# A change to a kernel

A Trainium2 kernel in raw Bass. Each change is traced through the code before it is run; then its result is given, and at the end why.

## The inputs

From the reference program:

~~~python
kernel_name = 'mk_adaln_d1_jaxref_r4_20a058'
_drawn_inputs = setup_inputs
def setup_inputs(seed: int=0):
    np.random.seed(seed)
    _w = jnp.asarray
    def _L0_attn_setup():
        import jax, jax.numpy as jnp
        import numpy as np
        EPS = 1e-06
        key = jax.random.key(seed)
        ks = jax.random.split(key, 8)
        B, S, D = (4, 512, 256)
        sc = 1.0 / np.sqrt(D)
        return {'x_seq': jax.random.normal(ks[0], (B, S, D), jnp.float32), 'Wq': jax.random.normal(ks[1], (D, D), jnp.float32) * sc, 'bq': jax.random.normal(ks[2], (D,), jnp.float32) * 0.01, 'Wk': jax.random.normal(ks[3], (D, D), jnp.float32) * sc, 'bk': jax.random.normal(ks[4], (D,), jnp.float32) * 0.01, 'Wv': jax.random.normal(ks[5], (D, D), jnp.float32) * sc, 'bv': jax.random.normal(ks[6], (D,), jnp.float32) * 0.01, 'gamma': jnp.float32(0.9)}
    _L0_attn_in = _L0_attn_setup()
    def _L0_ffn_setup():
        import jax, jax.numpy as jnp
        import numpy as np
        D_MODEL, D_FF, N_EXP = (256, 1024, 8)
        key = jax.random.key(seed)
        ks = jax.random.split(key, 8)
        s = lambda fan_in: 1.0 / np.sqrt(fan_in)
        x = jax.random.normal(ks[0], (4, 512, D_MODEL), dtype=jnp.float32)
        Wr = jax.random.uniform(ks[1], (N_EXP, D_MODEL), jnp.float32, -s(D_MODEL), s(D_MODEL))
        br = jax.random.uniform(ks[2], (N_EXP,), jnp.float32, -s(D_MODEL), s(D_MODEL))
        W1 = jax.random.uniform(ks[3], (N_EXP, D_FF, D_MODEL), jnp.float32, -s(D_MODEL), s(D_MODEL))
        b1 = jax.random.uniform(ks[4], (N_EXP, D_FF), jnp.float32, -s(D_MODEL), s(D_MODEL))
        W2 = jax.random.uniform(ks[5], (N_EXP, D_MODEL, D_FF), jnp.float32, -s(D_FF), s(D_FF))
        b2 = jax.random.uniform(ks[6], (N_EXP, D_MODEL), jnp.float32, -s(D_FF), s(D_FF))
        return {'x': x, 'Wr': Wr, 'br': br, 'W1': W1, 'b1': b1, 'W2': W2, 'b2': b2}
    _L0_ffn_in = _L0_ffn_setup()
    _L0_c = _w((lambda *s: np.random.randn(*s).astype(np.float32) * 0.05)(2, 256))
    _L0_wmod = _w((lambda *s: np.random.randn(*s).astype(np.float32) * 0.05)(256, 6 * 256) * 256 ** (-0.5))
    _d = {'L0_attn_x_seq': _L0_attn_in['x_seq'], 'L0_attn_Wq': _L0_attn_in['Wq'], 'L0_attn_bq': _L0_attn_in['bq'], 'L0_attn_Wk': _L0_attn_in['Wk'], 'L0_attn_bk': _L0_attn_in['bk'], 'L0_attn_Wv': _L0_attn_in['Wv'], 'L0_attn_bv': _L0_attn_in['bv'], 'L0_attn_gamma': _L0_attn_in['gamma'], 'L0_ffn_Wr': _L0_ffn_in['Wr'], 'L0_ffn_br': _L0_ffn_in['br'], 'L0_ffn_W1': _L0_ffn_in['W1'], 'L0_ffn_b1': _L0_ffn_in['b1'], 'L0_ffn_W2': _L0_ffn_in['W2'], 'L0_ffn_b2': _L0_ffn_in['b2'], 'L0_c': _L0_c, 'L0_wmod': _L0_wmod}
    _x0 = _d['L0_attn_x_seq']
    _d['L0_attn_x_seq'] = jax.random.normal(jax.random.fold_in(jax.random.key(seed), 1), (2, 2048, 256), dtype=_x0.dtype)
    del _x0
    return _d
def setup_inputs(seed=0):
    import zlib
    import numpy as np
    out = dict(_drawn_inputs(seed))
    spreads = {}
    factors = {'L0_attn_Wq': 5.674,
     'L0_attn_bq': 8.0,
     'L0_attn_Wk': 4.985,
     'L0_attn_bk': 8.0,
     'L0_attn_bv': 8.0,
     'L0_ffn_br': 3.467,
     'L0_ffn_b1': 8.0,
     'L0_ffn_b2': 8.0}
    for name, (base, spread) in spreads.items():
        noise = np.random.default_rng([zlib.crc32(name.encode()), seed]).standard_normal(out[name].shape)
        drawn = base * np.exp(spread * noise) if base else spread * noise
        out[name] = jnp.asarray(drawn.astype(out[name].dtype))
    for name, factor in factors.items():
        out[name] = (out[name] * factor).astype(out[name].dtype)
    return out
~~~

## The kernel

This version passes the check below. Parts that the changes do not touch are left out, as marked.

~~~python
from contextlib import ExitStack
import numpy as np
import concourse.bass as bass
from concourse import mybir
F32 = mybir.dt.float32
F16 = mybir.dt.float16
I32 = mybir.dt.int32
ALU = mybir.AluOpType
ACT = mybir.ActivationFunctionType
AX_X, AX_XY = mybir.AxisListType.X, mybir.AxisListType.XY
P = 128
B, S, D = 2, 2048, 256
DK = D // P
NE, F = 8, 1024
FK = F // P
NTOK = B * S
NCH = NTOK // P
NT = NCH + NE - 1
DZ = D + 1
LN_EPS, DEN_EPS = 1e-5, 1e-6
INIT = B * (DK + 1) + 3
LOAD, STATS, NORM, XPOSE, PROJ, SCORE, ATTEND, NORM2, XPOSE2, LOGIT = -6, -3, -2, -1, 0, 1, 2, 3, 4, 5
COLS = {}
_at = 0
for _name, _n in (("ident", P), ("before", P), ("ones", P), ("slot_no", P), ("tile_no", NT), ("weight8", NE),
                  ("bounds", NCH), ("chunk_less", NCH), ("lane", 1)):
    COLS[_name] = (_at, _at + _n)
    _at += _n
NCONST = _at
NM = 2 * NE
MW = DK * F
TOP = 14
EXPONENT = 0x7F800000
EXP_ONE = 1 << 23
HID_SCALE = 2.0 ** -23
def constants():
    p = np.arange(P)
    c = np.zeros((P, NCONST), np.float32)
    def put(name, value):
        a, b = COLS[name]
        c[:, a:b] = value
    put("ident", np.eye(P))
    put("before", p[:, None] < p[None, :])
    put("ones", 1.0)
    put("slot_no", p[None, :])
    put("tile_no", np.arange(NT)[None, :])
    put("weight8", NE - np.arange(NE)[None, :])
    put("bounds", (P * np.arange(NCH))[None, :])
    n = np.arange(NCH)
    put("chunk_less", ((n % B) * (S // P) + n // B - NTOK // P)[None, :])
    put("lane", p[:, None])
    return c
def need(eng, sem, count):
    if isinstance(count, int) and count <= 0:
        return
    eng.wait_ge(sem, count)
def slots(eng, unroll, first, loop, last, slot):
    for k in range(first, loop[0]):
        for u in range(unroll):
            slot(k, u)
    if loop[1] > loop[0]:
        with eng.Fori(loop[0], loop[1], 1) as k:
            for u in range(unroll):
                slot(k, u)
    for k in range(loop[1], last + 1):
        for u in range(unroll):
            slot(k, u)
def item(k, u, lag, unroll, count):
    q, r = divmod(u - lag, unroll)
    g = k + q
    n = g * unroll + r
    if isinstance(n, int) and not 0 <= n < count:
        return None
    return n, g, r
ATT = (B, -3, (4, 13), 18)
ATT_S = (B, -3, (4, 4), 18)
FFN = (4, -1, (2, 9), 9)
MAX, HI, LO = 0, 1, 2
PIECES, STAGES = 4, 4
def build(nc, x, wqkv, bqk, bvb, gamma, wr, brb, w_raw, b1, b2b, c_t, wmod, consts, out):
    rows = nc.dram_tensor("token_rows", [NTOK, 2 * D], F32, kind="Internal").ap()
    mods = nc.dram_tensor("mod_rows", [1, B * 4 * D], F32, kind="Internal").ap()
    with ExitStack() as ctx:
        def sb(name, shape, dt=F32):
            return ctx.enter_context(nc.sbuf_tensor(name, shape, dt))
        def sem(name):
            return ctx.enter_context(nc.semaphore(name))
        bank = {n: ctx.enter_context(nc.psum_tensor(f"ps_{n}", [P, 512], F32))
                for n in ("o", "kv0", "kv1", "qk", "va", "x", "h", "k")}
        w = sb("w", [P, NM + 1, 2, MW], F16)
        w_scale = sb("w_scale", [P, NM])
        w_unscale = sb("w_unscale", [P, NM])
        w_floor = sb("w_floor", [P, NM])
        cst = sb("cst", [P, NCONST])
        wqkv_sb = sb("wqkv_sb", [P, 3, DK, D])
        bqk_sb = sb("bqk_sb", [P, 2, DK])
        bv_sb = sb("bv_sb", [P, D])
        wr_sb = sb("wr_sb", [P, DK, NE])
        br_sb = sb("br_sb", [P, NE])
        b1_sb = sb("b1_sb", [P, NE, FK])
        b2_sb = sb("b2_sb", [P, NE, D])
        mod_t = sb("mod_t", [P, 2 * DK, B])
        mod_rows_sb = sb("mod_rows_sb", [P, B, 4, D])
        gate_a, shift_b, scale_b, gate_b = (mod_rows_sb[:, :, i, :] for i in range(4))
        logits = sb("logits", [P, NCH, NE])
        power = sb("power", [P, P])
        decay = sb("decay", [P, P])
        slot_token = sb("slot_token", [P, NT], I32)
        slot_late = sb("slot_late", [P, NT])
        slot_early = sb("slot_early", [P, NT])
        tile_matrix = sb("tile_matrix", [P, NT], I32)
        arena = sb("arena", [P, 9216])
        at = [0]
        def cut(*shape):
            n = int(np.prod(shape))
            v = arena[:, at[0]:at[0] + n]
            at[0] += n
            assert at[0] <= 9216, at
            if len(shape) == 2:
                v = v.rearrange("p (a b) -> p a b", a=shape[0])
            if len(shape) == 3:
                v = v.rearrange("p (a b c) -> p a b c", a=shape[0], b=shape[1])
            return v
        x_sb = cut(B, 4, D)
        xn1 = cut(B, D)
        h_t = cut(B, DK, P)
        q_t = cut(B, DK, P)
        k_t = cut(B, DK, P)
        qg_t = cut(B, DK, P)
        kg = cut(B, D)
        v_ext = cut(B, DZ + 1)
        att = cut(B, P)
        x1_sb = cut(B, D)
# ... lines 134 to 157 left out
        hid_parts = hid_s.bitcast(F16).rearrange("p r (i f t) -> p r i f t", i=2, f=FK)
        w1_now = w[:, NM]
        scale_now = sb("scale_now", [P, 4, 2])
        spare = w[:, 10:13].rearrange("p m i c -> p (m i c)").bitcast(F32)
# ... lines 162 to 181 left out
        def con(name):
            a, b = COLS[name]
            return cst[:, a:b]
# ... lines 185 to 222 left out
        (s_idx, s_prep, s_preps, s_tx, s_tt, s_hp, s_ha, s_hd, s_hx, s_hta, s_htd, s_y, s_ys, s_done) = map(sem, (
            "index_copied", "tile_constants_ready", "tile_constants_step", "tokens_transposed", "tok_t_ready",
            "hidden_done", "hidden_ready_act", "hidden_ready_dve", "hidden_transposed", "hid_t_ready_act",
            "hid_t_ready_dve", "y_done", "y_step", "rows_done"))
        scratch = arena[:, 4 * 2 * D:9216]
        chosen16 = scratch[:, 384:512].bitcast(F16)
        in_tile = scratch[:, 2112:2112 + NCH * NT].bitcast(F16).rearrange("p (n i t) -> p n i t", i=2, t=NT)
        hot_tile = scratch[:, 3392:3392 + NCH * NT // 2].bitcast(F16).rearrange("p (n t) -> p n t", t=NT)
        in_slot = scratch[:, 4096:4096 + NCH * P // 2].bitcast(F16).rearrange("p (n s) -> p n s", s=P)
        block = ctx.enter_context(nc.Block())
        def att_item(k, u, lag):
            return item(k, u, lag, B, NCH)
        def ffn_item(k, u, lag):
            return item(k, u, lag, FFN[0], NT)
        def alone(eng, *waits):
            for w, c in waits:
                need(eng, w, c)
                eng.sem_inc(s_marks, 1)
        def matrix_at(k, lag):
            m = k - lag
            return m if not isinstance(m, int) or 0 <= m < NM else None
        def landing(m):
            return (m + STAGES - 1 - (NM - 1) % STAGES) % STAGES + NM + 1 - STAGES
        def piece(v, i):
            return v[:, i * (MW // PIECES):(i + 1) * (MW // PIECES)]
        def raw_piece(m, i):
            return piece(raw_w[:, bass.ds(landing(m), 1), :].rearrange("p a c -> p (a c)"), i)
        def part_piece(m, part, i):
            return piece(w[:, bass.ds(m, 1), part, :].rearrange("p a c -> p (a c)"), i)
        def load_matrix(eng, m):
            alone(eng, (s_wraw, 16 * m), (s_wlo, m - STAGES + 1))
            eng.dma_start(raw_w[:, bass.ds(landing(m), 1), :].rearrange("p a c -> p (a c)"),
                          w_raw[bass.ds(m, 1)].rearrange("a p c -> p (a c)")).then_inc(s_wraw, 16)
        def token_row(g, r):
            return r * S + g * P
        @block.sync
        def _(sp):
            sp.dma_start(c_sb, c_t).then_inc(s_c, 16)
            def slot(k, u):
                if it := att_item(k, u, LOAD):
                    n, g, r = it
                    alone(sp, (s_x[r], g * 16), (s_x1, n - 7))
                    sp.dma_start(x_sb[:, r, bass.ds(g % 4, 1), :].rearrange("p a d -> p (a d)"),
                                 x[bass.ds(token_row(g, r), P), :]).then_inc(s_x[r], 16)
                    if isinstance(n, int) and n == 0:
                        sp.dma_start(cst[:], consts).then_inc(s_const, 16)
                    if isinstance(n, int) and n == 1:
                        sp.dma_start(wqkv_sb[:], wqkv).then_inc(s_wqkv, 16)
                        sp.dma_start(bqk_sb[:], bqk).then_inc(s_wqkv, 16)
                        sp.dma_start(bv_sb[:], bvb).then_inc(s_misc, 16)
                        sp.dma_start(wr_sb[:], wr).then_inc(s_misc, 16)
                        sp.dma_start(br_sb[:], brb).then_inc(s_misc, 16)
                        sp.dma_start(b1_sb[:], b1).then_inc(s_misc, 16)
                if u == 1 and isinstance(k, int) and -2 <= k < STAGES - 2:
                    load_matrix(sp, k + 2)
                if u == 0 and (not isinstance(k, int) or STAGES - 1 <= k < NM - 1):
                    load_matrix(sp, k + 1)
                if it := att_item(k, u, ATTEND):
                    n, g, r = it
                    alone(sp, (s_sx[r], g * 16), (s_x1, n + 1))
                    sp.dma_start(rows[bass.ds(token_row(g, r), P), 0:D], x1_sb[:, r, :]).then_inc(s_sx[r], 16)
                if isinstance(k, int) and k in (-1, 0) and u == 1:
                    i, (a, b) = k + 2, ((0, D), (D, 4 * D))[k + 1]
                    sp.wait_ge(s_modb_ready, i)
                    if i == 2:
                        sp.wait_ge(s_modl, 16)
                    sp.dma_start(mods.rearrange("a (b m) -> (a b) m", b=B)[:, a:b], mod2_sb[:, a:b]).then_inc(s_modd, 16)
                    sp.wait_ge(s_modd, 16 * i)
                    sp.dma_start(mod_rows_sb[:].rearrange("p b m d -> p b (m d)")[:, :, a:b],
                                 mods.rearrange("a (b m) -> a b m", b=B)[:, :, a:b].to_broadcast([P, B, b - a])
                                 ).then_inc(s_modl, 16)
                if isinstance(k, int) and (k, u) == (1, 0):
                    sp.dma_start(b2_sb[:], b2b).then_inc(s_b2, 16)
                if it := att_item(k, u, NORM2):
                    n, g, r = it
                    alone(sp, (s_sh[r], g * 16), (s_h2, n + 1))
                    sp.dma_start(rows[bass.ds(token_row(g, r), P), D:2 * D], h2[:, r, :]).then_inc(s_sh[r], 16)
            slots(sp, *ATT, slot)
        @block.gpsimd
        def _(pool):
            for b in range(B):
                for k in range(DK):
                    pool.memset(state[:, b, k, :], 0.0).then_inc(s_init, 1)
                pool.memset(v_ext[:, b, D:DZ], 1.0).then_inc(s_init, 1)
            def inverse_deviation(n, r, s_mv, mv, rs, s_step, s_free, s_ready):
                pool.wait_ge(s_mv, n + 1)
                need(pool, s_free, n - 1)
                pool.tensor_tensor(rs[:, r, 0:1], mv[:, r, 1:2], fixed[:, 1:2], ALU.add).then_inc(s_step, 1)
                pool.wait_ge(s_step, 3 * n + 1)
                pool.tensor_tensor(rs[:, r, 1:2], rs[:, r, 0:1], fixed[:, 0:1], ALU.pow).then_inc(s_step, 1)
                pool.wait_ge(s_step, 3 * n + 2)
                pool.tensor_tensor(rs[:, r, 3:4], mv[:, r, 0:1], rs[:, r, 1:2], ALU.mult).then_inc(s_step, 1)
                pool.wait_ge(s_step, 3 * n + 3)
                pool.tensor_tensor(rs[:, r, 2:3], rs[:, r, 3:4], fixed[:, 2:3], ALU.mult).then_inc(s_ready, 1)
            for i, value in enumerate((-0.5, LN_EPS, -1.0)):
                pool.memset(fixed[:, i:i + 1], value).then_inc(s_init, 1)
            pool.wait_ge(s_init, INIT)
            def slot(k, u):
                if it := att_item(k, u, NORM):
                    n, g, r = it
                    inverse_deviation(n, r, s_mv1, mv1, rs1, s_rs1s, s_xn1, s_rs1)
                if it := att_item(k, u, NORM2):
                    n, g, r = it
                    inverse_deviation(n, r, s_mv2, mv2, rs2, s_rs2s, s_xn2, s_rs2)
                    if isinstance(n, int) and n == 0:
                        pool.wait_ge(s_modl, 32)
                    pool.wait_ge(s_xn2, n + 1)
                    need(pool, s_h2x, n - 1)
                    need(pool, s_sh[r], 16 * g)
                    pool.tensor_tensor(xn2[:, r, :], xn2[:, r, :], scale_b[:, r, :], ALU.mult).then_inc(s_h2s, 1)
                    pool.wait_ge(s_h2s, n + 1)
                    pool.tensor_tensor(h2[:, r, :], xn2[:, r, :], shift_b[:, r, :], ALU.add).then_inc(s_h2, 1)
                if isinstance(k, int) and (k, u) == (1, 0):
                    pool.wait_ge(s_bound, 1)
                    pool.partition_all_reduce(b1_all, b1_max, P, bass.bass_isa.ReduceOp.max).then_inc(s_bmax, 1)
                    pool.wait_ge(s_xmost, 1)
                    pool.partition_all_reduce(x_all, x_most[:, 0:2], P, bass.bass_isa.ReduceOp.max).then_inc(s_xall, 1)
                if u == 0 and (m := matrix_at(k, MAX + 1)) is not None:
                    alone(pool, (s_wboth, m + 1))
                    pool.partition_all_reduce(all_max, lane_max, P, bass.bass_isa.ReduceOp.max).then_inc(s_wmax, 1)
                if it := att_item(k, u, PROJ):
                    n, g, r = it
                    if isinstance(n, int) and n == 0:
                        pool.wait_ge(s_decay, 1)
                    pool.wait_ge(s_q, n + 1)
                    need(pool, s_o, n - 1)
                    pool.tensor_tensor(qg_t[:, r], q_t[:, r],
                                       power[:].unsqueeze(1).to_broadcast([P, DK, P]),
                                       ALU.mult).then_inc(s_qg, 1)
            slots(pool, *ATT, slot)
            for b in range(B):
                pool.wait_ge(s_sx[b], 16 * (NCH // B))
                pool.wait_ge(s_sh[b], 16 * (NCH // B))
            pool.wait_ge(s_x1, NCH)
            pool.memset(tok, 0.0).then_inc(s_idx, 1)
            pool.wait_ge(s_idx, 1)
            pool.wait_ge(s_routed, 1)
            def slot(k, u):
                if it := ffn_item(k, u, -1):
                    n, g, r = it
                    pool.wait_ge(s_gpart, n + 1)
                    need(pool, s_done, n - 3)
                    pool.tensor_tensor(gate_now[:, r, :], gate_part[:, r % 2, 0, :], gate_part[:, r % 2, 1, :],
                                       ALU.add).then_inc(s_gate, 1)
                if it := ffn_item(k, u, 1):
                    n, g, r = it
                    landed = 16 * (2 * g + r // 2)
                    need(pool, s_out[r % 2], landed)
                    pool.tensor_copy(idx_out[:, r % 2:r % 2 + 1], slot_token[:, bass.ds(n, 1)]).then_inc(s_preps, 1)
                    pool.wait_ge(s_ys, 2 * n + 2)
                    pool.tensor_tensor(done_rows[:, r % 2, :], done_rows[:, r % 2, :], tok[:, r, 0:D],
                                       ALU.add).then_inc(s_done, 1)
                    alone(pool, (s_preps, n + 1), (s_done, n + 1))
                    pool.indirect_dma_start(out, bass.IndirectOffsetOnAxis(idx_out[:, r % 2:r % 2 + 1], 0),
                                            done_rows[:, r % 2, :], None, bounds_check=NTOK - 1,
                                            oob_is_err=False).then_inc(s_out[r % 2], 16)
                if it := ffn_item(k, u, -3):
                    n, g, r = it
                    need(pool, s_done, n - 3)
                    pool.tensor_copy(idx_in[:, r:r + 1], slot_token[:, bass.ds(n, 1)]).then_inc(s_idx, 1)
                    alone(pool, (s_idx, n + 2), (s_in[r], 16 * g))
                    pool.indirect_dma_start(tok[:, r, :], None, rows,
                                            bass.IndirectOffsetOnAxis(idx_in[:, r:r + 1], 0),
                                            bounds_check=NTOK - 1, oob_is_err=False).then_inc(s_in[r], 16)
                    m = pool.value_load(tile_matrix[0:1, bass.ds(n, 1)], min_val=0, max_val=NM - 2)
                    b1_of = b1_sb[:].rearrange("p e (a f) -> p (e a) f", a=2)[:, bass.ds(m, 2), :]
                    pool.tensor_tensor(b1_now[:, r, :], b1_of.rearrange("p a f -> p (a f)"),
                                       w_scale[:, bass.ds(m, 1)].to_broadcast([P, FK]), ALU.mult).then_inc(s_prep, 1)
# ... lines 391 to 400 left out
        def _(act):
# ... lines 402 to 406 left out
            def hi_piece(k, u, j):
                if (m := matrix_at(k, HI + 1 - u)) is not None:
                    i = 2 * (1 - u) + j
                    if i == 0:
                        act.wait_ge(s_wscale, m + 1)
                        if isinstance(m, int) and m > NM - STAGES:
                            act.wait_ge(s_wlo, m)
                    act.activation(part_piece(m, 0, i), raw_piece(m, i), ACT.Copy,
                                   scale=w_scale[:, bass.ds(m, 1)]).then_inc(s_whi, 1)
            def slot(k, u):
# ... lines 417 to 448 left out
                if it := att_item(k, u, XPOSE):
                    n, g, r = it
                    act.wait_ge(s_xt, n + 1)
                    if isinstance(n, int) and n == 0:
                        act.wait_ge(s_modt_ready, 1)
                    need(act, s_vp, n - 1)
# ... lines 455 to 467 left out
            def hidden(n, r, h):
                act.wait_ge(s_hp, 2 * n + h + 1)
                act.wait_ge(s_ready, n + 1)
                need(act, s_hlo, 2 * n + h - 1)
                for f in range(4 * h, 4 * h + 4):
                    last = act.activation(hid[:, f, :], bank[("qk", "va")[h]][:, (f % 4) * P:(f % 4 + 1) * P],
                                          ACT.Relu, bias=b1_now[:, r, f:f + 1], scale=HID_SCALE)
                last.then_inc(s_ha, 1)
            def hidden_hi(n, r, h):
                act.wait_ge(s_ha, 2 * n + h + 1)
                need(act, s_y, n - 1)
                act.activation(hid_parts[:, r % 2, 0, 4 * h:4 * h + 4, :], hid[:, 4 * h:4 * h + 4, :],
                               ACT.Copy).then_inc(s_hhi, 1)
            def slot(k, u):
                if it := ffn_item(k, u, -1):
                    n, g, r = it
                    if isinstance(n, int) and n == 0:
                        act.wait_ge(s_routed, 1)
                    need(act, s_gate, n - 1)
# ... lines 487 to 504 left out
        def _(dve):
            steps = [0]
            def step(ins):
                steps[0] += 1
                ins.then_inc(s_setup, 1)
                dve.wait_ge(s_setup, steps[0])
# ... lines 511 to 516 left out
            def powers():
                dve.wait_ge(s_const, 16)
                dve.wait_ge(s_gamma, 16)
                step(dve.tensor_tensor_scan(decay[:], gamma_sb.to_broadcast([P, P]), con("ident"), 0.0,
                                            ALU.mult, ALU.add))
                dve.tensor_tensor_scan(power[:], gamma_sb.to_broadcast([P, P]), con("ones"), 1.0,
                                       ALU.mult, ALU.mult).then_inc(s_decay, 1)
                dve.wait_ge(s_decay, 1)
            def first_stats(k, u):
                if it := att_item(k, u, STATS):
                    n, g, r = it
                    dve.wait_ge(s_x[r], 16 * (g + 1))
                    dve.bn_stats(st1[:, r, :], x_sb[:, r, g % 4, :]).then_inc(s_st1, 1)
            def first_mean_var(k, u):
                if it := att_item(k, u, STATS):
                    n, g, r = it
                    need(dve, s_rs1, n - 1)
                    dve.wait_ge(s_st1, n + 1)
                    dve.bn_aggr(mv1[:, r, :], st1[:, r, :]).then_inc(s_mv1, 1)
            def mod_widths():
                dve.wait_ge(s_modt, 1)
                m = bank["k"][:, 0:4 * B].rearrange("p (m b) -> p m b", b=B)
                dve.tensor_copy(mod_t[:, 0:DK, :], m[:, 0:DK, :])
                dve.tensor_scalar(mod_t[:, DK:2 * DK, :], m[:, DK:2 * DK, :], 1.0, None,
                                  ALU.add).then_inc(s_modt_ready, 1)
            def gate(to, src):
                step(dve.tensor_copy(raw_sb, src))
                step(dve.tensor_scalar(sign_sb, raw_sb, 0.0, 2.0, ALU.is_ge, ALU.mult))
                step(dve.scalar_tensor_tensor(mag_sb, raw_sb, -1.0, raw_sb, ALU.mult, ALU.max))
                step(dve.tensor_scalar(mag_sb, mag_sb, 0.25, None, ALU.max))
                return dve.scalar_tensor_tensor(to, sign_sb, -1.0, mag_sb, ALU.add, ALU.mult)
            def first_gate():
                dve.wait_ge(s_modb, 1)
                gate(mod2_sb[:, 0:D], bank["o"][0:B, 0:D]).then_inc(s_modb_ready, 1)
                dve.wait_ge(s_modb_ready, 1)
            def other_rows():
                dve.wait_ge(s_modb, 2)
                dve.tensor_copy(mod2_sb[:, D:2 * D], bank["h"][0:B, 0:D])
                dve.tensor_scalar(mod2_sb[:, 2 * D:3 * D], bank["h"][0:B, D:2 * D], 1.0, None, ALU.add)
                step(gate(mod2_sb[:, 3 * D:4 * D], bank["kv1"][0:B, 0:D]))
                dve.wait_ge(s_xbound, 1)
                dve.tensor_reduce(x_most[0:B, 0:1], mod2_sb[:, 2 * D:3 * D], AX_X, ALU.max, apply_absolute_value=True)
                dve.tensor_reduce(x_most[0:B, 1:2], mod2_sb[:, D:2 * D], AX_X, ALU.max,
                                  apply_absolute_value=True).then_inc(s_xmost, 1)
                dve.memset(small[:, 51:52], 0.0).then_inc(s_modb_ready, 1)
            def b1_bound():
                dve.wait_ge(s_misc, 64)
                dve.tensor_reduce(b1_max, b1_sb[:], AX_X, ALU.max, apply_absolute_value=True).then_inc(s_bound, 1)
            def scale_of(largest, scale, unscale, s_step, base, s_to):
                dve.tensor_scalar(bits.bitcast(I32), largest.bitcast(I32), EXPONENT, None,
                                  ALU.bitwise_and).then_inc(s_step, 1)
                dve.wait_ge(s_step, base + 1)
                dve.tensor_scalar(scale.bitcast(I32), bits.bitcast(I32), -1.0, float((TOP + 254) * EXP_ONE),
                                  ALU.mult, ALU.add)
                dve.tensor_scalar(unscale.bitcast(I32), bits.bitcast(I32), float(-TOP * EXP_ONE), None,
                                  ALU.add).then_inc(s_to, 1)
            def token_scale():
                dve.wait_ge(s_xall, 1)
                step(dve.scalar_tensor_tensor(x_most[:, 2:3], x_all[:, 0:1], float(D) ** 0.5, x_all[:, 1:2],
                                              ALU.mult, ALU.add))
                step(dve.tensor_scalar(x_most[:, 3:4], x_most[:, 2:3], 2.0 ** -60, None, ALU.max))
                scale_of(x_most[:, 3:4], x_scale, x_unscale, s_xstep, 0, s_xscale)
                dve.wait_ge(s_xscale, 1)
                step(dve.tensor_scalar(hid_unit, x_scale, HID_SCALE, None, ALU.mult))
                step(dve.tensor_scalar(y_unit, x_unscale, 1.0 / HID_SCALE, None, ALU.mult))
                step(dve.memset(w_floor[:], 2.0 ** -60))
                dve.wait_ge(s_bmax, 1)
                step(dve.tensor_scalar(w_floor[:, 0:NM:2], b1_all, hid_unit, 2.0, ALU.mult, ALU.mult))
                step(dve.tensor_scalar(w_floor[:], w_floor[:], 2.0 ** -60, None, ALU.max))
            def consts16():
                dve.tensor_copy(c16[:, 0:P], con("before"))
                dve.tensor_copy(c16[:, P:2 * P], con("ones"))
                step(dve.tensor_copy(c16[:, 2 * P:3 * P + NT], cst[:, COLS["slot_no"][0]:COLS["tile_no"][1]]))
            def max_piece(k, u, j):
                if (m := matrix_at(k, MAX)) is None:
                    return
                i = 2 * u + j
                if i == 0:
                    dve.wait_ge(s_wraw, 16 * (m + 1))
                last = dve.tensor_reduce(piece_max[:, i:i + 1], raw_piece(m, i), AX_X, ALU.max,
                                         apply_absolute_value=True)
                if i == PIECES - 1:
                    last.then_inc(s_wmaxh, 1)
                    dve.wait_ge(s_wmaxh, m + 1)
                    dve.tensor_reduce(lane_max, piece_max, AX_X, ALU.max).then_inc(s_wboth, 1)
            def lo_piece(k, u, j):
                if (m := matrix_at(k, LO)) is None:
                    return
                i = 2 * u + j
                dve.wait_ge(s_whi, PIECES * m + i + 1)
                last = dve.scalar_tensor_tensor(part_piece(m, 1, i), raw_piece(m, i), w_scale[:, bass.ds(m, 1)],
                                                part_piece(m, 0, i), ALU.mult, ALU.subtract)
                if i == PIECES - 1:
                    last.then_inc(s_wlo, 1)
            def slot(k, u):
                attend, score = att_item(k, u, ATTEND), att_item(k, u, SCORE)
                if attend:
                    n, g, r = attend
                    if n == 0:
                        dve.wait_ge(s_modl, 16)
                    dve.wait_ge(s_o, n + 1)
                    dve.tensor_scalar(den[:, r, 0:1], bank["o"][:, D:DZ], DEN_EPS, None, ALU.add).then_inc(s_den, 1)
                first_stats(k, u)
                if attend:
                    dve.wait_ge(s_den, n + 1)
                    dve.reciprocal(den[:, r, 1:2], den[:, r, 0:1]).then_inc(s_rden, 1)
                lo_piece(k, u, 0)
                if attend:
                    dve.wait_ge(s_rden, n + 1)
                    dve.scalar_tensor_tensor(attended[:, r, :], bank["o"][:, 0:D], den[:, r, 1:2], gate_a[:, r, :],
                                             ALU.mult, ALU.mult).then_inc(s_atn, 1)
                first_mean_var(k, u)
                if score:
                    n = score[0]
                    dve.wait_ge(s_sc, n + 1)
                    need(dve, s_o, n - 1)
                    dve.tensor_tensor(att[:, score[2], :], bank["va"][:, D:D + P], decay[:], ALU.mult).then_inc(s_att, 1)
                if attend:
                    n, g, r = attend
                    dve.wait_ge(s_atn, n + 1)
                    need(dve, s_sx[r], 16 * g)
                    need(dve, s_xn2, n - 1)
                    dve.tensor_tensor(x1_sb[:, r, :], attended[:, r, :], x_sb[:, r, g % 4, :],
                                      ALU.add).then_inc(s_x1, 1)
                    dve.wait_ge(s_kv, n + 1)
                    for h in range(DK):
                        last = dve.scalar_tensor_tensor(state[:, r, h, 0:DZ], state[:, r, h, 0:DZ],
                                                        power[:, P - 1:P], bank[f"kv{h}"][:, 0:DZ],
                                                        ALU.mult, ALU.add)
                    last.then_inc(s_state, 1)
                    dve.wait_ge(s_x1, n + 1)
                    dve.bn_stats(st2[:, r, :], x1_sb[:, r, :]).then_inc(s_st2, 1)
                max_piece(k, u, 0)
                if attend:
                    need(dve, s_rs2, n - 1)
                    dve.wait_ge(s_st2, n + 1)
                    dve.bn_aggr(mv2[:, r, :], st2[:, r, :]).then_inc(s_mv2, 1)
                if it := att_item(k, u, LOGIT):
                    n, g, r = it
                    dve.wait_ge(s_lg, n + 1)
                    dve.tensor_tensor(logits[:, n, :], bank["h"][:, D:D + NE], br_sb[:], ALU.add).then_inc(s_lgr, 1)
                if it := att_item(k, u, PROJ):
                    n, g, r = it
                    dve.wait_ge(s_vp, n + 1)
                    if n == 0:
                        dve.wait_ge(s_init, INIT)
                    need(dve, s_kv, n - 1)
                    dve.tensor_tensor(v_ext[:, r, 0:D], bank["va"][:, 0:D], bv_sb[:], ALU.add).then_inc(s_v, 1)
                lo_piece(k, u, 1)
                if (k, u) == (1, 0):
                    token_scale()
                if (k, u) == (2, 0):
                    consts16()
                if u == 0 and (m := matrix_at(k, HI)) is not None:
                    dve.wait_ge(s_wmax, m + 1)
                    dve.tensor_tensor(w_most, all_max, w_floor[:, m:m + 1], ALU.max).then_inc(s_wfloor, 1)
                    dve.wait_ge(s_wfloor, m + 1)
                    scale_of(w_most, w_scale[:, m:m + 1], w_unscale[:, m:m + 1], s_wbits, m, s_wscale)
                if (k, u) == (-2, 1):
                    mod_widths()
                    powers()
                if (k, u) == (-1, 1):
                    first_gate()
                if (k, u) == (0, 1):
                    other_rows()
                    b1_bound()
                max_piece(k, u, 1)
            slots(dve, *ATT_S, slot)
            hops = [0]
            def hop(ins):
                hops[0] += 1
                ins.then_inc(s_route, 1)
                dve.wait_ge(s_route, hops[0])
            top = scratch[:, 0:NCH]
            hot = scratch[:, 64:64 + NCH * NE].rearrange("p (n e) -> p n e", e=NE)
            best = scratch[:, 320:320 + NCH]
            chosen_ne = chosen16.rearrange("p (e n) -> p n e", e=NE)
            upto = scratch[:, 640:640 + NE * NCH + 1]
            count = scratch[:, 900:900 + NE]
            full = scratch[:, 908:908 + NE]
            upto_tile = scratch[:, 916:916 + NE]
            first = scratch[:, 924:924 + NE]
            over = scratch[:, 1024:1280].rearrange("p (e n) -> p e n", e=NE)
            place = scratch[:, 1280:1536]
            pos = scratch[:, 1536:1568]
            pos_i = scratch[:, 1568:1600].bitcast(I32)
            pos_tile = scratch[:, 1600:1632].bitcast(I32)
            pos_slot_i = scratch[:, 1632:1664].bitcast(I32)
            pos_slot = scratch[:, 1664:1696]
            late = scratch[:, 1696:1696 + NT * NE].rearrange("p (t e) -> p t e", e=NE)
            tile_f = scratch[:, 2016:2016 + NT]
            token_f = scratch[:, 2056:2056 + NT]
            dve.wait_ge(s_lgr, NCH)
            for b in range(B):
                dve.wait_ge(s_sx[b], 16 * (NCH // B))
                dve.wait_ge(s_sh[b], 16 * (NCH // B))
            hop(dve.tensor_reduce(top, logits[:], AX_X, ALU.max))
            hop(dve.tensor_tensor(hot, logits[:], top.unsqueeze(2).to_broadcast([P, NCH, NE]), ALU.is_equal))
            hop(dve.tensor_tensor(hot, hot, con("weight8").unsqueeze(1).to_broadcast([P, NCH, NE]), ALU.mult))
            hop(dve.tensor_reduce(best, hot, AX_X, ALU.max))
            hop(dve.tensor_tensor(chosen_ne, hot, best.unsqueeze(2).to_broadcast([P, NCH, NE]), ALU.is_equal))
            dve.memset(upto[:, 0:1], 0.0).then_inc(s_chosen, 1)
            dve.wait_ge(s_rank, 1)
            one = con("ones")[:, 0:1]
            hop(dve.tensor_tensor_scan(upto[:, 1:1 + NE * NCH], one.to_broadcast([P, NE * NCH]), bank["va"][:, 0:NE * NCH], 0.0,
                                       ALU.mult, ALU.add))
            ends = upto[:, NCH:NE * NCH + 1:NCH]
            starts = upto[:, 0:NE * NCH:NCH]
            hop(dve.tensor_tensor(count, ends, starts, ALU.subtract))
            hop(dve.tensor_tensor(over, count.unsqueeze(2).to_broadcast([P, NE, NCH]),
                                  con("bounds").unsqueeze(1).to_broadcast([P, NE, NCH]), ALU.is_gt))
            hop(dve.tensor_reduce(full, over, AX_X, ALU.add))
            hop(dve.tensor_tensor_scan(upto_tile, one.to_broadcast([P, NE]), full, 0.0,
                                       ALU.mult, ALU.add))
            hop(dve.tensor_tensor(first, upto_tile, full, ALU.subtract))
            hop(dve.scalar_tensor_tensor(first, first, float(P), starts, ALU.mult, ALU.subtract))
            hop(dve.tensor_tensor(place, bank["qk"][:, 0:NE * NCH], upto[:, 0:NE * NCH], ALU.add))
            place_en = place.rearrange("p (e n) -> p e n", e=NE)
            hop(dve.tensor_tensor(place_en, place_en, first.unsqueeze(2).to_broadcast([P, NE, NCH]), ALU.add))
            hop(dve.tensor_tensor(place, place, chosen16, ALU.mult))
            hop(dve.tensor_reduce(pos, place.rearrange("p (e n) -> p n e", e=NE), AX_X, ALU.add))
# ... lines 738 to 762 left out
            def hidden_lo(n, r, h):
                dve.wait_ge(s_hhi, 2 * n + h + 1)
                dve.tensor_tensor(hid_parts[:, r % 2, 1, 4 * h:4 * h + 4, :], hid[:, 4 * h:4 * h + 4, :],
                                  hid_parts[:, r % 2, 0, 4 * h:4 * h + 4, :], ALU.subtract).then_inc(s_hlo, 1)
            def last_tile(it):
                return isinstance(it[0], int) and it[0] == NT - 1
            def copy_w1(m, n, i):
                if i == 1:
                    need(dve, s_hp, 2 * n)
                of = w[:, bass.ds(m, 1)].rearrange("p a i (h f) -> p (a i h) f", h=DK)
                now = w1_now.rearrange("p i (h f) -> p (i h) f", h=DK)
                dve.tensor_copy(now[:, :, i * F // 2:(i + 1) * F // 2],
                                of[:, :, i * F // 2:(i + 1) * F // 2]).then_inc(s_w1, 1)
            def slot(k, u):
                if it := ffn_item(k, u, -1):
                    alone(dve, (s_hp, 2 * it[0] - 1))
                    m = dve.value_load(tile_matrix[0:1, bass.ds(it[0], 1)], min_val=0, max_val=NM - 2)
                    copy_w1(m, it[0], 0)
                    if cur := ffn_item(k, u, 0):
# ... lines 782 to 792 left out
                if it := ffn_item(k, u, 1):
                    n, g, r = it
                    alone(dve, (s_out[r % 2], 16 * (2 * g + r // 2)), (s_y, n + 1))
                    m = dve.value_load(tile_matrix[0:1, bass.ds(n, 1)], min_val=0, max_val=NM - 2)
                    b2_of = b2_sb[:].rearrange("p e (a d) -> p (e a) d", a=2)[:, bass.ds(m, 2), :]
                    dve.scalar_tensor_tensor(done_rows[:, r % 2, :], bank["o"][:, 0:D], scale_now[:, r, 1:2],
# ... lines 799 to 805 left out
        def _(pe):
# ... lines 807 to 813 left out
            def mod_rows(name, a, b):
                for k in range(DK):
                    last = pe.matmul(bank[name][0:B, 0:b - a], c_silu[:, k, :], wmod_sb[:, k, a:b],
                                     start=(k == 0), stop=(k == DK - 1))
                return last
            def slot(k, u):
                if it := att_item(k, u, ATTEND):
                    n, g, r = it
                    if isinstance(n, int) and n == 0:
                        pe.wait_ge(s_init, INIT)
                        pe.wait_ge(s_modb_ready, 1)
# ... lines 825 to 833 left out
                    last.then_inc(s_o, 1)
                    if isinstance(n, int) and n == 0:
                        pe.wait_ge(s_modb_ready, 2)
                    pe.wait_ge(s_kg, n + 1)
# ... lines 838 to 844 left out
                    pe.wait_ge(s_h2t, n + 1)
                    for h in range(DK):
                        last = pe.matmul(bank["h"][:, D:D + NE], h2_t[:, r, h, :], wr_sb[:, h, :],
                                         start=(h == 0), stop=(h == DK - 1))
                    last.then_inc(s_lg, 1)
                if it := att_item(k, u, SCORE):
                    n, g, r = it
                    pe.wait_ge(s_k, n + 1)
                    need(pe, s_kg, n)
                    for h in range(DK):
                        last = pe.transpose(bank["k"][:, h * P:(h + 1) * P], k_t[:, r, h, :], ident)
                    last.then_inc(s_kx, 1)
                    pe.wait_ge(s_v, n + 1)
                    for h in range(DK):
                        last = pe.matmul(bank["va"][:, D:D + P], k_t[:, r, h, :], q_t[:, r, h, :],
                                         start=(h == 0), stop=(h == DK - 1))
                    last.then_inc(s_sc, 1)
                if it := att_item(k, u, PROJ):
                    n, g, r = it
                    if isinstance(n, int) and n == 0:
                        pe.wait_ge(s_wqkv, 32)
                    pe.wait_ge(s_ht, n + 1)
                    need(pe, s_k, n)
                    for m in range(2):
                        for c in range(DK):
                            for h in range(DK):
                                last = pe.matmul(bank["qk"][:, (m * DK + c) * P:(m * DK + c + 1) * P],
                                                 wqkv_sb[:, m, h, c * P:(c + 1) * P], h_t[:, r, h, :],
                                                 start=(h == 0), stop=(h == DK - 1))
                    last.then_inc(s_qkp, 1)
                    need(pe, s_att, n)
                    for h in range(DK):
                        last = pe.matmul(bank["va"][:, 0:D], h_t[:, r, h, :], wqkv_sb[:, 2, h, :],
                                         start=(h == 0), stop=(h == DK - 1))
                    last.then_inc(s_vp, 1)
                if it := att_item(k, u, XPOSE2):
                    n, g, r = it
                    pe.wait_ge(s_h2, n + 1)
                    need(pe, s_h2t, n)
                    need(pe, s_lgr, n)
                    for h in range(DK):
                        last = pe.transpose(bank["h"][:, h * P:(h + 1) * P], h2[:, r, h * P:(h + 1) * P], ident)
                    last.then_inc(s_h2x, 1)
                if it := att_item(k, u, XPOSE):
                    n, g, r = it
                    if isinstance(n, int) and n == 0:
                        pe.wait_ge(s_const, 16)
                    pe.wait_ge(s_xn1, n + 1)
                    need(pe, s_ht, n)
                    for h in range(DK):
                        last = pe.transpose(bank["x"][:, h * P:(h + 1) * P], xn1[:, r, h * P:(h + 1) * P], ident)
                    last.then_inc(s_xt, 1)
                if isinstance(k, int) and (k, u) == (-1, 1):
                    pe.wait_ge(s_cmod[1], 16)
                    mod_rows("o", 2 * D, 3 * D).then_inc(s_modb, 1)
                if isinstance(k, int) and (k, u) == (0, 0):
                    pe.wait_ge(s_cmod[2], 16)
                    mod_rows("h", 3 * D, 5 * D)
                    mod_rows("kv1", 5 * D, 6 * D).then_inc(s_modb, 1)
            slots(pe, *ATT, slot)
            pe.wait_ge(s_chosen, 1)
            pe.matmul(bank["qk"][:, 0:NE * NCH], before16, chosen16, start=True, stop=True)
            pe.matmul(bank["va"][:, 0:NE * NCH], ones16, chosen16, start=True, stop=True).then_inc(s_rank, 1)
            for n in range(NCH):
                if n % (NCH // 4) == 0:
                    pe.wait_ge(s_bits, n // (NCH // 4) + 1)
                last = pe.matmul(bank["x"][:, 0:2 * NT], in_slot[:, n, :],
                                 in_tile[:, n].rearrange("p i t -> p (i t)"), start=(n == 0), stop=(n == NCH - 1))
            last.then_inc(s_ids, 1)
            pe.wait_ge(s_routed, 1)
            pe.wait_ge(s_wlo, NM)
            parts = ((0, 0), (0, 1), (1, 0))
            def slot(k, u):
                if it := ffn_item(k, u, 0):
                    n, g, r = it
                    pe.wait_ge(s_tlo, n + 1)
                    for i, name in enumerate(("qk", "va")):
                        pe.wait_ge(s_w1, 2 * n + i + 1)
                        need(pe, s_ha, 2 * n + i - 1)
                        for f in range(4 * i, 4 * i + 4):
                            for q, (a, b) in enumerate(parts):
                                for h in range(DK):
                                    at_w = h * F + f * P
                                    last = pe.matmul(bank[name][:, (f % 4) * P:(f % 4 + 1) * P],
                                                     w1_now[:, a, at_w:at_w + P], tok_parts[:, r % 2, b, h, :],
                                                     start=(q == 0 and h == 0), stop=(q == 2 and h == DK - 1))
                        last.then_inc(s_hp, 1)
                if it := ffn_item(k, u, -1):
                    n, g, r = it
                    pe.wait_ge(s_in[r], 16 * (g + 1))
                    need(pe, s_tlo, n)
                    for h in range(DK):
                        last = pe.transpose(bank["h"][:, h * P:(h + 1) * P],
                                            tok[:, r, D + h * P:D + (h + 1) * P], ident)
                    last.then_inc(s_tx, 1)
                if it := ffn_item(k, u, 1):
                    n, g, r = it
                    m = pe.value_load(tile_matrix[0:1, bass.ds(n, 1)], min_val=0, max_val=NM - 2)
                    pe.wait_ge(s_hlo, 2 * n + 2)
                    need(pe, s_ys, 2 * n - 1)
                    for f in range(FK):
                        for q, (a, b) in enumerate(parts):
                            last = pe.matmul(bank["o"][:, 0:D], hid_parts[:, r % 2, b, f, :],
                                             w[:, bass.ds(m + 1, 1), a, f * D:(f + 1) * D].rearrange("p a d -> p (a d)"),
                                             start=(f == 0 and q == 0), stop=(f == FK - 1 and q == 2))
                    last.then_inc(s_y, 1)
            slots(pe, *FFN, slot)
def kernel(L0_attn_x_seq, L0_attn_Wq, L0_attn_bq, L0_attn_Wk, L0_attn_bk, L0_attn_Wv, L0_attn_bv, L0_attn_gamma,
           L0_ffn_Wr, L0_ffn_br, L0_ffn_W1, L0_ffn_b1, L0_ffn_W2, L0_ffn_b2, L0_c, L0_wmod):
    import concourse.bacc as bacc
    from concourse.bass_utils import run_bass_kernel_spmd
    def by_width(a):
        a = np.asarray(a)
        return np.moveaxis(a.reshape(*a.shape[:-1], -1, P), -1, 0)
    def rows_of(a, shape):
        return np.broadcast_to(np.asarray(a).reshape(1, -1), (P, int(np.prod(shape)))).reshape(P, *shape)
    qkv = np.stack([np.asarray(w) for w in (L0_attn_Wq, L0_attn_Wk, L0_attn_Wv)])
    consts = constants()
    laid = {
# ... lines 964 to 970 left out
        "w_raw": np.stack([
            by_width(L0_ffn_W1).transpose(1, 0, 3, 2).reshape(NE, P, MW),
            by_width(L0_ffn_W2).transpose(1, 0, 3, 2).reshape(NE, P, MW),
        ], 1).reshape(NM, P, MW),
        "b1": by_width(L0_ffn_b1),
        "b2b": rows_of(L0_ffn_b2, (NE, D)),
# ... lines 977 to 982 left out
    for name, a in laid.items():
        a = np.ascontiguousarray(a)
        arrays[f"in_{name}"] = a
        args.append(nc.dram_tensor(f"in_{name}", a.shape, mybir.dt.from_np(a.dtype), kind="ExternalInput").ap())
    args.append(nc.dram_tensor("out_rows", (NTOK, D), F32, kind="ExternalOutput").ap())
# ... lines 988 to 991 left out
~~~

## The check

Each version is built for the chip and then run in the instruction-level simulator with its race detector on. The run must end, and the outputs must be finite and agree with the reference within bounds. A version can fail by a data race, a semaphore race, a deadlock, NaN or inf, wrong values, a read of memory that it has not written, or a refusal by the build. The simulator fills memory that was never written with NaN and refuses most reads of bytes that still belong to an earlier tile.

## Change 1, to the kernel above

~~~diff
--- before.py
+++ after.py
@@ -75,7 +75,7 @@
 ATT = (B, -3, (4, 13), 18)
 ATT_S = (B, -3, (4, 4), 18)
 FFN = (4, -1, (2, 9), 9)
-MAX, HI, LO = 0, 1, 2
+MAX, HI, LO = -1, 0, 1
 PIECES, STAGES = 4, 4
 def build(nc, x, wqkv, bqk, bvb, gamma, wr, brb, w_raw, b1, b2b, c_t, wmod, consts, out):
     rows = nc.dram_tensor("token_rows", [NTOK, 2 * D], F32, kind="Internal").ap()
@@ -275,13 +275,13 @@
                         sp.dma_start(b1_sb[:], b1).then_inc(s_misc, 16)
                 if u == 1 and isinstance(k, int) and -2 <= k < STAGES - 2:
                     load_matrix(sp, k + 2)
-                if u == 0 and (not isinstance(k, int) or STAGES - 1 <= k < NM - 1):
-                    load_matrix(sp, k + 1)
+                if u == 0 and (not isinstance(k, int) or STAGES - 2 <= k < NM - 2):
+                    load_matrix(sp, k + 2)
                 if it := att_item(k, u, ATTEND):
                     n, g, r = it
                     alone(sp, (s_sx[r], g * 16), (s_x1, n + 1))
                     sp.dma_start(rows[bass.ds(token_row(g, r), P), 0:D], x1_sb[:, r, :]).then_inc(s_sx[r], 16)
-                if isinstance(k, int) and k in (-1, 0) and u == 1:
+                if isinstance(k, int) and (k, u) in ((-1, 1), (0, 0)):
                     i, (a, b) = k + 2, ((0, D), (D, 4 * D))[k + 1]
                     sp.wait_ge(s_modb_ready, i)
                     if i == 2:
@@ -332,7 +332,7 @@
                     pool.tensor_tensor(xn2[:, r, :], xn2[:, r, :], scale_b[:, r, :], ALU.mult).then_inc(s_h2s, 1)
                     pool.wait_ge(s_h2s, n + 1)
                     pool.tensor_tensor(h2[:, r, :], xn2[:, r, :], shift_b[:, r, :], ALU.add).then_inc(s_h2, 1)
-                if isinstance(k, int) and (k, u) == (1, 0):
+                if isinstance(k, int) and (k, u) == (0, 0):
                     pool.wait_ge(s_bound, 1)
                     pool.partition_all_reduce(b1_all, b1_max, P, bass.bass_isa.ReduceOp.max).then_inc(s_bmax, 1)
                     pool.wait_ge(s_xmost, 1)
@@ -663,7 +663,7 @@
                     need(dve, s_kv, n - 1)
                     dve.tensor_tensor(v_ext[:, r, 0:D], bank["va"][:, 0:D], bv_sb[:], ALU.add).then_inc(s_v, 1)
                 lo_piece(k, u, 1)
-                if (k, u) == (1, 0):
+                if (k, u) == (0, 0):
                     token_scale()
                 if (k, u) == (2, 0):
                     consts16()
@@ -677,9 +677,10 @@
                     powers()
                 if (k, u) == (-1, 1):
                     first_gate()
-                if (k, u) == (0, 1):
+                if (k, u) == (-1, 1):
+                    b1_bound()
+                if (k, u) == (0, 0):
                     other_rows()
-                    b1_bound()
                 max_piece(k, u, 1)
             slots(dve, *ATT_S, slot)
             hops = [0]
@@ -897,7 +898,6 @@
                 if isinstance(k, int) and (k, u) == (-1, 1):
                     pe.wait_ge(s_cmod[1], 16)
                     mod_rows("o", 2 * D, 3 * D).then_inc(s_modb, 1)
-                if isinstance(k, int) and (k, u) == (0, 0):
                     pe.wait_ge(s_cmod[2], 16)
                     mod_rows("h", 3 * D, 5 * D)
                     mod_rows("kv1", 5 * D, 6 * D).then_inc(s_modb, 1)
~~~

### Trace

1. The diff, hunk by hunk.
 - Constants: `MAX, HI, LO` go from 0, 1, 2 to -1, 0, 1. This touches `raw_w`, `w`, `lane_max`, `all_max`, `w_scale` and the semaphores `s_wraw`, `s_wboth`, `s_wmax`, `s_wscale`, `s_whi`, `s_wlo`.
 - SP loads: the u == 0 loads become `load_matrix(sp, k + 2)` for 2 <= k < 14.
 - SP mods: the i = 2 transfer moves from (0,1) to (0,0). It uses `mods`, `mod_rows_sb`, `s_modd`, `s_modl`.
 - Pool: the two `partition_all_reduce` of `b1_max` and `x_most` move from (1,0) to (0,0). They use `s_bound`, `s_xmost`, `s_bmax`, `s_xall`.
 - DVE: `token_scale()` moves from (1,0) to (0,0).
 - DVE: `b1_bound()` moves from (0,1) to (-1,1), and `other_rows()` from (0,1) to (0,0).
 - PE: the `mod_rows` into banks h and kv1 move from (0,0) to (-1,1), under `s_cmod[2]` and `s_modb`.

2. Lags. `matrix_at(k, MAX)` gives m = k + 1, so the maximum of matrix 0 is taken at k = -1 and that of 15 at k = 14. Pool's `MAX + 1` gives m = k, HI on DVE gives m = k, and LO gives m = k - 1. ACT's `HI + 1 - u` gives m = k at u = 1 (pieces 0, 1) and m = k - 1 at u = 0 (pieces 2, 3). Is every matrix still covered? Lag 1 ends at m = 15 for k = 16, inside the last k = 18.

3. Loads. At u == 1, k = -2..1 issue m = 0..3. At u == 0, k = 2, 3 issue 4, 5, the loop k = 4..12 issues 6..14, and k = 13 issues 15. The count is 16, each once and in order. Load 4 at k = 2 needs `s_wlo` >= 1, and LO of matrix 0 runs at k = 1. Load 6 at k = 4 needs 3, and LO of matrix 2 runs at k = 3. These waits point backwards, so no cycle arises here. `landing(m)` reduces to 13 + m % 4, so four stages stay distinct.

4. First maximum. DVE at (-1,0) waits `s_wraw` 16, and SP issued that load at (-2,1). At (0,0), m = 1 waits 32, from the SP load at (-1,1), which precedes SP's wait for `s_modb_ready` 1 in that slot. This supply holds.

5. PE move. At (-1,1) the moved matmuls write `bank["h"]` and `bank["kv1"]`. Does an earlier user conflict? `XPOSE2` has lag 4, so bank h is first transposed into at k = 2. kv1 belongs to the state product, and PE holds that behind `pe.wait_ge(s_modb_ready, 2)` at the first ATTEND, (1,0). The reads in `other_rows` come after `dve.wait_ge(s_modb, 2)`. PE reaches the second increment with no DVE dependence beyond the transposes already issued. The ordering of these two banks is closed by those waits.

6. `b1_bound` at (-1,1): DVE waits `s_misc` 64. SP issues four `s_misc` transfers in the LOAD item n == 1. With lag -6 that item falls at k = -3 for u = 0 or 1, or in slots cut off before it: u - lag = 6 gives q = 3, r = 0, so n = 0 is (-3,0) and n = 1 is (-3,1). The transfers are long issued, so `s_bound` reaches 1.

7. DVE slot (0,0), run in program order. `attend` is None, since ATTEND n = 0 is (1,0). `score` is None, since SCORE n = 0 is (0,1). `first_stats` has n = 3. `lo_piece` has m = -1 and returns. `first_mean_var` needs `s_rs1` 2, which Pool supplies at (-1,0) and (-1,1). `max_piece(0, 0, 0)` runs for m = 1. PROJ n = 0 waits `s_vp` 1 and writes `v_ext`. Then the printed order is: `lo_piece(k, u, 1)`, `if (k, u) == (0, 0): token_scale()`, the HI block, the (-1,1) entries, and only then `if (k, u) == (0, 0): other_rows()`.

8. Question: can `token_scale()` proceed before `other_rows()`? Its first line is `dve.wait_ge(s_xall, 1)`. The printed increment of `s_xall` is on Pool, on the all-reduce of `x_most[:, 0:2]`, directly behind `pool.wait_ge(s_xmost, 1)`. The printed increment of `s_xmost` sits in `other_rows`, on the reduce writing `x_most[0:B, 1:2]`. That instruction is on DVE, later in the same slot.

9. Following the values: Pool at (0,0) passes NORM n = 2 because `s_mv1` 3 comes from DVE (-1,1). It passes `s_bound` 1 and issues the `b1_all` reduction, then stands at `s_xmost` >= 1 with the value 0. DVE stands at `s_xall` >= 1 with the value 0. DVE's queue is strict FIFO in the Trainium skill's PSUM page, and waits are taken in each engine's own stream, so `other_rows` cannot overtake `token_scale`. In the earlier arrangement `other_rows` ran at (0,1) and `token_scale` at (1,0), which put the producer first. Now both share (0,0) with the consumer first.

10. Could another instruction supply `s_xmost`? Parts of kernel and slot are left out, on ACT among others. But the purpose of that semaphore is to announce the two `x_most` reductions, which are both in `other_rows`; `s_xbound`, a different semaphore, is what `other_rows` itself waits on. Nothing printed offers a second source for `s_xmost` or `s_xall`.

11. Remaining places. SP at (0,0) waits `s_modb_ready` 2, which is the last line of `other_rows`, so SP stops as well. PE later stops at its `s_modb_ready` 2. The HI block at (0,0) would read `w_floor` from `token_scale`, which comes before it, so that order is right in itself. The reads of `b1_all` are behind `s_bmax`.

12. Weighing. The shift of lags and loads counts out, and the moved PSUM writes are guarded. The circular wait DVE `s_xall` → Pool `s_xmost` → DVE `other_rows` is certain on every schedule and is met at (0,0), before the first attention chunk finishes. No earlier race or bad value was found. The forecast is a deadlock.

Verdict before the run: it deadlocks (chance of passing: 2 in 100).

### Result

The version deadlocked.

~~~text
DeadlockException: Deadlock detected!
simulate(): machine quiescent with 23 timeline(s) still parked — deadlock:
  core 0 I-1942: parked on SemWait { wait: SyncWait { sync_type: semaphore, id: 120, ant_name: Some("w_scale_ready"), wait_mode: sem_ge_imm, wait_value: Some(1), wait_reg: None }, receive_overhead_ns: 8 }
  core 0 I-2971: parked on SemWait { wait: SyncWait { sync_type: semaphore, id: 113, ant_name: Some("x_bound_all"), wait_mode: sem_ge_imm, wait_value: Some(1), wait_reg: None }, receive_overhead_ns: 7 }
  core 0 I-476: parked on SemWait { wait: SyncWait { sync_type: semaphore, id: 112, ant_name: Some("x_bound_lane"), wait_mode: sem_ge_imm, wait_value: Some(1), wait_reg: None }, receive_overhead_ns: 35 }
[cut]
~~~

## Trying a fix

Steps 7 to 9 found it. I-2971, parked on `x_bound_all` >= 1, is `token_scale()`; I-476, on `x_bound_lane` >= 1, is Pool's wait for `other_rows()`. I-1942 awaits `w_scale_ready`, the HI block's increment behind them. The message is cut. `other_rows()` must precede `token_scale()`.

~~~diff
--- before.py
+++ after.py
@@ -665,4 +665,5 @@
                 lo_piece(k, u, 1)
                 if (k, u) == (0, 0):
+                    other_rows()
                     token_scale()
                 if (k, u) == (2, 0):
@@ -680,6 +681,4 @@
                 if (k, u) == (-1, 1):
                     b1_bound()
-                if (k, u) == (0, 0):
-                    other_rows()
                 max_piece(k, u, 1)
             slots(dve, *ATT_S, slot)
~~~

`s_xmost` is now raised before DVE waits for `s_xall`, so Pool can supply it, and `w_floor` is still written before the HI block reads it. DVE already passed `s_vp` 1, so PE had passed `s_cmod[2]`. `s_setup` is counted in call order and stays consistent. The remaining risk is the left-out source of `s_xbound`, or left-out buffers sharing `w`, whose matrices are now written one round earlier. Neither looks likely to fail. Chance of passing: 85 in 100.

The patched version passed the check.

The run confirms that calling `other_rows()` above `token_scale()` ends the circular wait, and that the shifted lags, loads and matmuls pass together in this check; the patched version was not run on a chip, and no hunk was tested alone. The patch cures the fault by order alone, with no added wait, and gives up no part of the change. The forecast's doubts about `s_xbound` and buffers sharing `w` concern left-out lines; the pass bears out its reading.

## Why change 1 failed

The deciding rule comes from the code: a wait in one engine's stream holds everything behind it, including the producer that would end the wait.

A chip would hang too (not run): the Trainium skill's PSUM page makes the VectorE queue strict FIFO, and its page on debugging hangs lists unsatisfiable semaphore waits as a cause.

The trace in hindsight. The forecast of a deadlock was right, by the real cause. Steps 8 and 9 decided it. Recounted: NORM n = 2 falls at (0,0) and needs `s_mv1` 3 from (-1,1); `s_misc` reaches 4 × 16 = 64; `landing(m)` is 13 + m % 4; the loads number 16.

One side remark in step 11 does not hold: PE does not get as far as its `s_modb_ready` 2 wait at (1,0). It stops no later than slot (0,1), where PROJ n = 1 has `need(pe, s_att, n)`, that is `s_att` >= 1, and that increment belongs to DVE's score in (0,1), behind the blocked `token_scale`. The forecast does not rest on it.

Step 10 rested partly on left-out lines, inferring from the purpose of `s_xmost` that no second source exists; the parked waits on the two semaphores show that no other source supplied either count. The pass of the patched version supports steps 2 to 6 on the shifted lags, loads and moved matmuls.

To carry over. When calls are moved within one engine's stream, whether into one slot or across slots, check their program order against any round trip through another engine: the call that feeds that engine must precede the call that waits for its answer.
